# A change to a kernel

A Trainium2 kernel in Tile for eight cores. Each change is traced through the code before it is run; then its result is given, and at the end why.

## The inputs

From the reference program:

~~~python
kernel_name = 'mk_flamingo_gated_d1_seqx_r4_e72141'
~~~

The reference program's inputs, by name, type and shape, before any split over the cores:

~~~text
x: bfloat16 [8, 512, 256]
ctx_512: bfloat16 [8, 1601, 128]
g_xattn: bfloat16 [1]
g_ffn: bfloat16 [1]
L0_xattn_Wk: bfloat16 [256, 256]
L0_xattn_bk: bfloat16 [256]
L0_xattn_Wq: bfloat16 [256, 256]
L0_xattn_bq: bfloat16 [256]
L0_xattn_Wv: bfloat16 [256, 256]
L0_xattn_bv: bfloat16 [256]
L0_xattn_Wck: bfloat16 [128, 256]
L0_xattn_bck: bfloat16 [256]
L0_xattn_Wcq: bfloat16 [256, 256]
L0_xattn_bcq: bfloat16 [256]
L0_xattn_Wcv: bfloat16 [128, 256]
L0_xattn_bcv: bfloat16 [256]
L0_xattn_Wp: bfloat16 [256, 256]
L0_xattn_bp: bfloat16 [256]
L0_ffn_router_W: bfloat16 [2, 256, 6]
L0_ffn_router_b: bfloat16 [2, 6]
L0_ffn_gate_bias: bfloat16 [2, 6]
L0_ffn_exp_Wup: bfloat16 [6, 256, 256]
L0_ffn_exp_bup: bfloat16 [6, 256]
L0_ffn_exp_Wg: bfloat16 [6, 256, 256]
L0_ffn_exp_bg: bfloat16 [6, 256]
L0_ffn_exp_Wdown: bfloat16 [6, 256, 256]
L0_ffn_exp_bdown: bfloat16 [6, 256]
L0_ffn_share_Wup: bfloat16 [256, 512]
L0_ffn_share_bup: bfloat16 [512]
L0_ffn_share_Wg: bfloat16 [256, 256]
L0_ffn_share_bg: bfloat16 [256]
L0_ffn_share_Wdown: bfloat16 [256, 256]
L0_ffn_share_bdown: bfloat16 [256]
L0_ffn_norm_w: bfloat16 [2, 256]
~~~

## The kernel

This version passes the check below. Parts that the changes do not touch are left out, as marked.

~~~python
import concourse.bass as bass
from concourse import mybir
BF = mybir.dt.bfloat16
F32 = mybir.dt.float32
I32 = mybir.dt.int32
H16 = mybir.dt.float16
F32R = mybir.dt.float32r
AF = mybir.ActivationFunctionType
OP = mybir.AluOpType
AX = mybir.AxisListType
PSUM = bass.MemoryType.PSUM
T = 512
NK = 1601
NKT = 13
SAFE2 = (60.0 / 0.25) ** 2
H = 16
E = 6
def input_shard_spec():
    b = ("core_a", "core_b", "hbm")
    return {"x": (b, None, None), "ctx_512": (b, None, None)}
def kernel(tc, ins, outs):
    nc = tc.nc
    out = outs[0]
    ctxs = []
    def pool(**kw):
        c = tc.tile_pool(**kw)
        p = c.__enter__()
        ctxs.append(c)
        return p
    cst = pool(name="cst", bufs=1)
    wrk = pool(name="wrk", bufs=2)
    pp = pool(name="pp", bufs=5)
    ps_s = pool(name="ps_s", bufs=2, space=PSUM)
    ps_a = pool(name="ps_a", bufs=2, space=PSUM)
    ps_m = pool(name="ps_m", bufs=2, space=PSUM)
    def mm_tile(shape, dt=F32):
        return ps_m.tile(shape, dt, name="mm", tag="mm")
    ident = cst.tile([128, 128], BF, name="ident")
    nc.gpsimd.memset(ident[:], 0.0)
    nc.gpsimd.affine_select(out=ident[:], in_=ident[:], compare_op=OP.not_equal, fill=1.0, base=0,
                            pattern=[[-1, 128]], channel_multiplier=1)
    rows1 = cst.tile([8, 128], BF, name="rows1")
    ctx_sb = cst.tile([128, NKT, 128], BF, name="ctx_sb")
    nc.vector.memset(ctx_sb[:, 12, :], 0.0)
    identh = cst.tile([128, 128], H16, name="identh")
    nc.gpsimd.memset(identh[:], 0.0)
    nc.gpsimd.affine_select(out=identh[:], in_=identh[:], compare_op=OP.not_equal, fill=1.0, base=0,
                            pattern=[[-1, 128]], channel_multiplier=1)
    ones_r = cst.tile([1, 128], H16, name="ones_r")
    nc.vector.memset(ones_r[:], 1.0)
    zrow = cst.tile([1, 512], BF, name="zrow")
    nc.vector.memset(zrow[:], 0.0)
    blk = cst.tile([128, 8], F32, name="blk")
    nc.vector.tensor_reduce(blk[:], ident[:].rearrange("p (a b) -> p a b", b=16), op=OP.add, axis=AX.X)
    blkw = cst.tile([128, 216], BF, name="blkw")
    nc.gpsimd.memset(blkw[:], 0.0)
    ones32 = cst.tile([32, 128], BF, name="ones32")
    nc.vector.memset(ones32[:], 1.0)
    x_sb = cst.tile([128, 4, 256], BF, name="x_sb")
# ... lines 60 to 62 left out
    def load_w(name, rows=256, cols=256, eng=None):
        t = cst.tile([128, rows // 128, cols], BF, name="w_" + name)
        (eng or nc.sync).dma_start(out=t[:], in_=ins[name][:, :].rearrange("(c p) n -> p c n", p=128))
        return t
# ... lines 67 to 81 left out
    rows2 = cst.tile([34, 128], BF, name="rows2")
# ... lines 83 to 89 left out
    bprow = cst.tile([1, 256], BF, name="bprow")
    ld(out=bprow[:], in_=ins["L0_xattn_bp"][:].unsqueeze(0))
    bdn = cst.tile([8, 256], BF, name="bdn")
# ... lines 93 to 95 left out
    gts = cst.tile([128, 2], BF, name="gts")
    ld(out=gts[:, 0:1], in_=ins["g_xattn"][:].partition_broadcast(128))
    ld(out=gts[:, 1:2], in_=ins["g_ffn"][:].partition_broadcast(128))
    rbb = cst.tile([128, 2, 2, 6], BF, name="rbb")
    ld(out=rbb[:, :, 0, :], in_=ins["L0_ffn_router_b"][:, :].partition_broadcast(128))
    ld(out=rbb[:, :, 1, :], in_=ins["L0_ffn_gate_bias"][:, :].partition_broadcast(128))
    nwb = cst.tile([128, 2, 256], BF, name="nwb")
    ld(out=nwb[:], in_=ins["L0_ffn_norm_w"][:, :].partition_broadcast(128))
    rw = cst.tile([128, 2, 2, 6], BF, name="rw")
# ... lines 105 to 107 left out
    bqk = cst.tile([128, 8], F32, name="bqk")
    nc.vector.tensor_copy(bqk[:], pt[:, 0:8])
    mhalf = cst.tile([128, 2], F32, name="mhalf")
    nc.gpsimd.memset(mhalf[:], -0.5)
    def rsqrt(dst, src, n, tag):
        if tag != "m":
            nc.gpsimd.tensor_tensor(dst, src, mhalf[:, 0:n], op=OP.pow)
            return
        hb = wrk.tile([128, n], F32, name="rs_h", tag="rs_h" + tag)
        nc.vector.tensor_scalar(hb[:], src, -0.5, None, op0=OP.mult)
        i = wrk.tile([128, n], I32, name="rs_i", tag="rs_i" + tag)
        nc.vector.tensor_scalar(i[:], src.bitcast(I32), 1, None, op0=OP.logical_shift_right)
        nc.vector.tensor_scalar(i[:], i[:], -1.0, float(0x5F3759DF), op0=OP.mult, op1=OP.add)
        y = i[:].bitcast(F32)
        for it in range(2):
            t = wrk.tile([128, n], F32, name="rs_t", tag="rs_t" + tag)
            nc.vector.tensor_tensor(t[:], y, y, op=OP.mult)
            nc.vector.tensor_tensor(t[:], t[:], hb[:], op=OP.mult)
            o = dst if it == 1 else wrk.tile([128, n], F32, name="rs_y", tag="rs_y" + tag)[:]
            nc.vector.scalar_tensor_tensor(o, t[:], 1.5, y, op0=OP.add, op1=OP.mult)
            y = o
    def layernorm(dsts, srcs, tag):
        n = len(srcs)
        mv = wrk.tile([128, n, 2], F32, name="ln_mv", tag="ln_mv" + tag)
        for i in range(n):
            st = wrk.tile([128, 6], F32, name="ln_st", tag="ln_st")
            nc.vector.bn_stats(st[:], srcs[i])
            nc.vector.bn_aggr(mv[:, i, :], st[:])
        ve = wrk.tile([128, n], F32, name="ln_ve", tag="ln_ve" + tag)
        nc.vector.tensor_scalar(ve[:], mv[:, :, 1], 1e-5, None, op0=OP.add)
        r = wrk.tile([128, n], F32, name="ln_r", tag="ln_r" + tag)
        rsqrt(r[:], ve[:], n, tag)
        for i in range(n):
            nc.vector.tensor_scalar(dsts[i], srcs[i], mv[:, i, 0:1], r[:, i:i + 1], op0=OP.subtract, op1=OP.mult)
    xn = cst.tile([128, 4, 256], H16, name="xn")
    xnT = cst.tile([128, 2, T], H16, name="xnT")
    def ln_half(ch, eng):
        ts = range(2 * ch, 2 * ch + 2)
        layernorm([xn[:, t, :] for t in ts], [x_sb[:, t, :] for t in ts], "a")
        ptx = mm_tile([128, 2, 256], H16)
        for c in range(2):
            for u, t in enumerate(ts):
                nc.tensor.transpose(ptx[:, c, 128 * u:128 * u + 128], xn[:, t, 128 * c:128 * c + 128], identh[:])
        eng(xnT[:, :, 256 * ch:256 * ch + 256], ptx[:])
    ctxT = cst.tile([128, NKT * 128], BF, name="ctxT")
    def ctx_t(q, eng):
        n = 4 if q < 3 else 1
        ptx = mm_tile([128, 512], BF)
        for t in range(n):
            nc.tensor.transpose(ptx[:, 128 * t:128 * t + 128], ctx_sb[:, 4 * q + t, :], ident[:])
        eng(ctxT[:, 512 * q:512 * q + 128 * n], ptx[:, 0:128 * n])
    ctx_t(0, nc.scalar.copy)
    ln_half(0, nc.vector.tensor_copy)
    identf = cst.tile([128, 128], F32, name="identf")
    nc.gpsimd.tensor_copy(identf[:], identh[:])
    nc.gpsimd.tensor_copy(blkw[:, 104:112], blk[:])
    def vec_bias(dst, src, col):
        nc.vector.tensor_scalar(dst, src, bqk[:, col:col + 1], None, op0=OP.add)
    def act_bias(dst, src, col):
        nc.scalar.activation(dst, src, AF.Identity, bias=bqk[:, col:col + 1])
    qz = {k: [cst.tile([128, 2, 8, 256], H16, name=f"qz{k}{G}", tag=f"qz{k}{G}") for G in range(2)] for k in "sc"}
    kT = {"s": [cst.tile([128, T], H16, name=f"kT{G}") for G in range(2)],
          "c": [cst.tile([128, NKT * 128], H16, name=f"ckT{G}") for G in range(2)]}
    for G in range(2):
        nc.gpsimd.memset(kT["c"][G][:, NK:], 0.0)
    vS = cst.tile([128, 4, H, 17], H16, name="vS")
    vC = cst.tile([128, NKT, H, 17], H16, name="vC")
    nc.gpsimd.memset(vS[:, :, :, 16], 1.0)
    nc.gpsimd.memset(vC[:, :, :, 16], 1.0)
    qraw = {k: [cst.tile([128, T], H16, name=f"q{k}{G}") for G in range(2)] for k in "sc"}
    def proj_x(w, G, ch, bi, dst, evac=None):
        p = mm_tile([128, 256])
        for c in range(2):
            nc.tensor.matmul(p[:], w[:, c, 128 * G:128 * G + 128], xnT[:, c, 256 * ch:256 * ch + 256],
                             start=(c == 0), stop=(c == 1))
        (evac or vec_bias)(dst[:, 256 * ch:256 * ch + 256], p[:], bi + G)
    def proj_q(kind, G, ch, evac=None):
        w, bi = (wq, 0) if kind == "s" else (wcq, 2)
        proj_x(w, G, ch, bi, qraw[kind][G], evac)
    def mask_q(kind, G, ch, heads):
        for h in heads:
            nc.vector.tensor_scalar(qz[kind][G][:, ch, h, :], qraw[kind][G][:, 256 * ch:256 * ch + 256],
                                    blk[:, h:h + 1], None, op0=OP.mult)
    def proj_k(G, ch, evac=None):
        proj_x(wk, G, ch, 4, kT["s"][G], evac)
    def proj_ck(G, q, evac=None):
        n = 512 if q < 3 else NK - 1536
        p = mm_tile([128, 512])
        nc.tensor.matmul(p[:, 0:n], wck[:, 0, 128 * G:128 * G + 128], ctxT[:, 512 * q:512 * q + n], start=True, stop=True)
        (evac or vec_bias)(kT["c"][G][:, 512 * q:512 * q + n], p[:, 0:n], 6 + G)
    def proj_vs(ch):
        t = 2 * ch
        p = mm_tile([128, 2, 256])
        for u in range(2):
            for c in range(2):
                nc.tensor.matmul(p[:, u, :], xnT[:, c, 128 * (t + u):128 * (t + u) + 128], wv[:, c, :],
                                 start=(c == 0), stop=(c == 1))
        nc.vector.tensor_copy(vS[:, t:t + 2, :, 0:16], p[:].rearrange("p t (h d) -> p t h d", d=16))
    def proj_vc(t):
        m = min(2, NKT - t)
        p = mm_tile([128, 2, 256])
        for u in range(m):
            nc.tensor.matmul(p[:, u, :], ctxT[:, 128 * (t + u):128 * (t + u) + 128], wcv[:, 0, :], start=True, stop=True)
        nc.vector.tensor_copy(vC[:, t:t + m, :, 0:16], p[:, 0:m, :].rearrange("p t (h d) -> p t h d", d=16))
# ... lines 212 to 226 left out
    def need_pv(kind, kt):
        if kind == "c" and kt % 2 == 0:
            proj_vc(kt)
        elif kind == "s" and kt == 0:
            proj_vs(0)
    flag_i = cst.tile([1, 1], I32, name="flag_i")
    flag_v = []
    def phase_a_fill():
# ... lines 235 to 274 left out
        for i in range(npc + 2):
            if i < npc:
                sq = wrk.tile([128, 512], BF, name="sq", tag="sq", bufs=3)
# ... lines 278 to 288 left out
        nm = wrk.tile([8 * npc, 1], F32, name="nm", tag="nm", bufs=1)
        nc.vector.tensor_reduce(nm[:], pn[:], op=OP.max, axis=AX.X)
        yield
        yield
        p = mm_tile([1, 8 * npc])
        nc.tensor.matmul(p[:], nm[:], identf[0:8 * npc, 0:8 * npc], start=True, stop=True)
        yield
        row = wrk.tile([1, 14, 8], F32, name="nrow", tag="nrow", bufs=1)
        nc.vector.tensor_copy(row[:, 0:npc, :].rearrange("p a b -> p (a b)"), p[:])
        for i in (8, 10, 12):
            nc.vector.tensor_tensor(row[:, 6:8, :], row[:, 6:8, :], row[:, i:i + 2, :], op=OP.max)
        nc.vector.tensor_tensor(row[:, 0:4, :], row[:, 0:4, :], row[:, 4:8, :], op=OP.mult)
        f1 = wrk.tile([1, 2], BF, name="f1", tag="f1", bufs=1)
        f2 = wrk.tile([1, 1], F32, name="f2", tag="f2", bufs=1)
        nc.vector.tensor_reduce(f2[:], row[:, 0:4, :], op=OP.max, axis=AX.XY)
        nc.vector.tensor_scalar(f2[:], f2[:], SAFE2, None, op0=OP.is_le)
        nc.vector.tensor_scalar(f1[:, 0:1], f2[:], -1.0, 1.0, op0=OP.mult, op1=OP.add)
        nc.vector.tensor_copy(flag_i[:], f1[:, 0:1])
        yield
        yield
        yield
        with tc.high_priority():
            flag_v.append(nc.values_load(flag_i[0:1, 0:1], min_val=0, max_val=1))
        yield
    bff = cst.tile([128, 34], F32, name="bff")
    bfh = cst.tile([128, 34], F32, name="bfh")
    brow = cst.tile([1, 256], H16, name="brow")
    tg = cst.tile([128, 2], F32, name="tg")
    rwf = cst.tile([128, 2, 2, 6], F32, name="rwf")
    def ffn_prep():
        pt = mm_tile([128, 64], BF)
        nc.tensor.transpose(pt[:, 0:34], rows2[:], ident[0:34, 0:34])
        nc.vector.tensor_copy(bff[:], pt[:, 0:34])
        nc.vector.tensor_scalar(bfh[:], bff[:], 0.5, None, op0=OP.mult)
        yield
        bvs = cst.tile([128, 2], H16, name="bvs")
        nc.vector.tensor_tensor(bvs[:], bff[:, 30:32], bff[:, 32:34], op=OP.add)
        pb = mm_tile([1, 256])
        for c in range(2):
            nc.tensor.matmul(pb[:], bvs[:, c:c + 1], wp[:, c, :], start=(c == 0), stop=(c == 1))
        nc.vector.tensor_tensor(brow[:], pb[:], bprow[:], op=OP.add)
        yield
        nc.scalar.activation(tg[:], gts[:], AF.Tanh)
        nc.gpsimd.tensor_copy(rwf[:], rw[:])
        yield
    def tile_r(name, cols=256):
        return cst.tile([128, 2, cols], F32R, name="w_" + name)
    def load_r(t, name, e=None):
        src = ins[name][:, :] if e is None else ins[name][e, :, :]
        nc.gpsimd.tensor_copy(t[0:1, 0, 0:1], kT["c"][0][0:1, 0:1])
        nc.gpsimd.dma_start(out=t[:], in_=src.rearrange("(c p) n -> p c n", p=128))
    swup = tile_r("swup", 512)
    swg = tile_r("swg")
# ... lines 342 to 344 left out
    for n in ("Wup", "Wg", "Wdown"):
        ew[n] = [cst.tile([128, 2, 256], F32R, name=f"e{n}{e}") for e in range(E)]
    sel = cst.tile([8, 8, 128], H16, name="sel")
    def weight_loads():
        load_r(swup, "L0_ffn_share_Wup")
        yield
        load_r(swg, "L0_ffn_share_Wg")
        yield
        load_r(swd, "L0_ffn_share_Wdown")
        yield
        for e in range(E):
            for n in ("Wup", "Wg", "Wdown"):
                load_r(ew[n][e], "L0_ffn_exp_" + n, e)
                yield
            if e == 0:
                nc.gpsimd.tensor_scalar(swdh[:], swd[:].bitcast(F32), 0.5, None, op0=OP.mult)
                nc.gpsimd.memset(sel[:], 0.0)
                nc.gpsimd.affine_select(out=sel[:], in_=sel[:], compare_op=OP.not_equal, fill=1.0, base=0,
                                        pattern=[[-1, 8], [0, 128]], channel_multiplier=1)
                yield
    every = cst.tile([128, 8, 512], BF, name="every")
    def attention(chs, ys, mT=None, first=False, last_acc=None, deferred=None):
        W, nt = 256, 2
# ... lines 368 to 380 left out
        def scores(i):
# ... lines 382 to 384 left out
            sc = ps_s.tile([128, 4, 256], F32, name="sc", tag="sc")
# ... lines 386 to 390 left out
            else:
                for j in range(4):
                    r = 16 * (kind == "c") + 4 * g + j
                    mrow = wrk.tile([32, 256], BF, name="mrow", tag="mrow")
# ... lines 395 to 398 left out
        def exps(i):
            ch, g, b0, b1, kind, kt, qs, w = items[i]
            q0 = 256 * ch
            sc = scs.pop(i)
            p = pp.tile([128, 4, 256], BF, name="p", tag="p")
            nc.scalar.activation(p[:, :, 0:w], sc[:, :, 0:w], AF.Exp, scale=0.25)
            if kind == "s" and kt * 128 >= q0:
                nc.gpsimd.affine_select(out=p[:, :, 0:128], in_=p[:, :, 0:128],
                                        pattern=[[0, 4], [1, 128]], base=0, channel_multiplier=-1,
                                        compare_op=OP.is_ge, fill=0.0)
            return p
        def pv(i, p):
# ... lines 411 to 414 left out
            elif b0:
                at = ps_a.tile([128, 512], F32, name="acc", tag="acc")
# ... lines 417 to 419 left out
            if b0:
                nc.tensor.matmul(at[:, 0:ncol], zrow[:, 0:128], zrow[:, 0:ncol],
                                 start=True, stop=False, skip_group_check=True)
            acc = at[:, 0:ncol].rearrange("p (a b c d) -> p a b c d", a=nt, b=2, c=4)
            rows = 65 if (kind == "c" and kt == 12) else 128
            v = vS if kind == "s" else vC
            for j in range(4):
                for u in range(w // 128):
                    qt = (qs - q0) // 128 + u
                    nc.tensor.matmul(acc[:, qt, 0 if kind == "s" else 1, j, :],
                                     p[0:rows, j, 128 * u:128 * u + 128],
                                     v[0:rows, kt, 4 * g + j, :],
                                     start=False, stop=False, skip_group_check=True)
            y = ys[ch]
            def finish():
                rc = wrk.tile([128, nt * 8], F32, name="rc", tag="rc")
                af = acc.rearrange("p a b c d -> p (a b c) d")
                nc.vector.reciprocal(rc[:], af[:, :, 16])
                ym = wrk.tile([128, nt, 2, 64], F32, name="ym", tag="ym")
                nc.vector.tensor_tensor(ym[:].rearrange("p a b (c d) -> p (a b c) d", d=16), af[:, :, 0:16],
                                        rc[:].unsqueeze(2).to_broadcast([128, nt * 8, 16]), op=OP.mult)
                nc.gpsimd.tensor_tensor(y[:, :, 64 * g:64 * g + 64], ym[:, :, 0, :], ym[:, :, 1, :], op=OP.add)
            if b1:
                if ch == 1 and g == 3:
                    if deferred is not None:
                        deferred.extend([finish, at])
                else:
                    finish()
        def prep(fn, i):
            if first and 0 <= i < n0:
                fn(items[i][4], items[i][5])
# ... lines 451 to 467 left out
    def row_max():
        mT = cst.tile([32, T], BF, name="mT")
        for qt in range(4):
            m = wrk.tile([128, 32], F32, name="mx", tag="mx", bufs=1)
            for h in range(16):
                G = h // 8
                lq = {k: qz[k][G][:, qt // 2, h % 8, 128 * (qt % 2):128 * (qt % 2) + 128] for k in "sc"}
                n = 128 * qt + 128
                sc = ps_s.tile([128, 4, 256], F32, name="sc", tag="sc")
                s1 = sc[:].rearrange("p a b -> p (a b)")
                nc.tensor.matmul(s1[:, 0:n], lq["s"], kT["s"][G][:, 0:n], start=True, stop=True)
                st = wrk.tile([128, 512], F32, name="mst", tag="yz", bufs=1)
                nc.vector.tensor_copy(st[:, 0:n], s1[:, 0:n])
                nc.gpsimd.affine_select(out=st[:, n - 128:n], in_=st[:, n - 128:n], pattern=[[-1, 128]], base=0,
                                        channel_multiplier=1, compare_op=OP.is_ge, fill=-3.0e38)
                nc.vector.tensor_reduce(m[:, h:h + 1], st[:, 0:n], op=OP.max, axis=AX.X)
                mc = wrk.tile([128, 4], F32, name="mxc", tag="mxc")
                for q in range(4):
                    nq = 512 if q < 3 else NK - 1536
                    if q % 2 == 0:
                        sc = ps_s.tile([128, 4, 256], F32, name="sc", tag="sc")
                        s1 = sc[:].rearrange("p a b -> p (a b)")
                    o = 512 * (q % 2)
                    nc.tensor.matmul(s1[:, o:o + nq], lq["c"], kT["c"][G][:, 512 * q:512 * q + nq], start=True, stop=True)
                    nc.vector.tensor_reduce(mc[:, q:q + 1], s1[:, o:o + nq], op=OP.max, axis=AX.X)
                nc.vector.tensor_reduce(m[:, 16 + h:17 + h], mc[:], op=OP.max, axis=AX.X)
            mb = wrk.tile([128, 32], BF, name="mxb", tag="mxb", bufs=1)
            nc.vector.tensor_scalar(mb[:], m[:], -1.0, None, op0=OP.mult)
            pm = mm_tile([32, 128], BF)
            nc.tensor.transpose(pm[:], mb[:], ident[:])
            nc.vector.tensor_copy(mT[:, 128 * qt:128 * qt + 128], pm[:])
        return mT
    def attn_post(q0, y, res, tail):
        W, nt = 256, 2
        yT = wrk.tile([128, 2, W], H16, name="yT", tag="yT")
        pty = mm_tile([128, 2, W], H16)
        for u in range(nt):
            for c in range(2):
                nc.tensor.transpose(pty[:, c, 128 * u:128 * u + 128], y[:, u, 128 * c:128 * c + 128], identh[:])
        nc.vector.tensor_copy(yT[:], pty[:])
        yield
        yield
        x1 = wrk.tile([128, nt, 256], F32, name="x1", tag="x1")
        for u in range(nt):
            po = mm_tile([128, 256])
            for c in range(2):
                nc.tensor.matmul(po[:], yT[:, c, 128 * u:128 * u + 128], wp[:, c, :], start=(c == 0), stop=False)
            nc.tensor.matmul(po[:], ones_r[:], brow[:], start=False, stop=True)
            nc.vector.scalar_tensor_tensor(x1[:, u, :], po[:], tg[:, 0:1], x_sb[:, q0 // 128 + u, :],
                                           op0=OP.mult, op1=OP.add)
        yield
        xf = wrk.tile([128, nt, 256], F32, name="xf", tag="xf")
        layernorm([xf[:, u, :] for u in range(nt)], [x1[:, u, :] for u in range(nt)], "b" if tail else "m")
        res.append((x1, xf))
        for _ in range(4):
            yield
    def to_T(xf, W):
        nt = W // 128
        xfT = wrk.tile([128, 2, W], F32, name="xfT", tag="xfT", bufs=1)
        xfR = wrk.tile([128, 2, W], F32R, name="xfR", tag="xfR", bufs=1)
        ptx = mm_tile([128, 2, W])
        for u in range(nt):
            for c in range(2):
                nc.tensor.transpose(ptx[:, c, 128 * u:128 * u + 128], xf[:, u, 128 * c:128 * c + 128], identf[:])
        nc.vector.tensor_copy(xfR[:], ptx[:])
        nc.scalar.copy(xfT[:], ptx[:])
        return xfT, xfR
    def ffn(x1, xf, q0, W, ob, tail):
        nt = W // 128
        for j in range(2):
            hbs, hws, pgts, avs = {}, {}, {}, {}
            wT = wrk.tile([8, W], H16, name="wT", tag="wT")
            wB = wrk.tile([128, E, W], H16, name="wB", tag="wB", bufs=1)
            wb = wrk.tile([128, nt, 8], H16, name="wb", tag="wb")
            xfT, xfR = to_T(xf, W)
            z = ps_a.tile([128, nt, 256], F32, name="z", tag="acc")
            nc.tensor.matmul(z[:].rearrange("p a b -> p (a b)"), zrow[:, 0:128], zrow[:, 0:nt * 256],
                             start=True, stop=False, skip_group_check=True)
            yield
            yield
            def router():
                pg = mm_tile([128, nt, 8])
                for u in range(nt):
                    for c in range(2):
                        nc.tensor.matmul(pg[:, u, 0:6], xfT[:, c, 128 * u:128 * u + 128], rwf[:, j, c, :],
                                         start=(c == 0), stop=(c == 1))
                gb = wrk.tile([128, nt, 2, 8], F32, name="gb", tag="gb")
                nc.vector.memset(gb[:, :, :, 6:8], -1e30)
                nc.vector.tensor_tensor(gb[:, :, 0, 0:6], pg[:, :, 0:6],
                                        rbb[:, j, 0, :].unsqueeze(1).to_broadcast([128, nt, 6]), op=OP.add)
                nc.vector.tensor_tensor(gb[:, :, 1, 0:6], gb[:, :, 0, 0:6],
                                        rbb[:, j, 1, :].unsqueeze(1).to_broadcast([128, nt, 6]), op=OP.add)
                m8 = wrk.tile([128, nt, 8], F32, name="m8", tag="m8")
                selw = wrk.tile([128, nt, 6], F32, name="selw", tag="selw")
                gm = wrk.tile([128, nt, 6], F32, name="gm", tag="gm")
                sm = wrk.tile([128, nt], F32, name="sm", tag="sm")
                for u in range(nt):
                    nc.vector.max(m8[:, u, :], gb[:, u, 1, :])
                for u in range(nt):
                    nc.vector.tensor_scalar(selw[:, u, :], gb[:, u, 1, 0:6], m8[:, u, 1:2], 0.5, op0=OP.is_ge, op1=OP.mult)
                nc.vector.tensor_tensor(gm[:], selw[:], gb[:, :, 0, 0:6], op=OP.mult)
                nc.vector.tensor_reduce(sm[:], gm[:], op=OP.add, axis=AX.X)
                nc.vector.tensor_tensor(gm[:], gb[:, :, 0, 0:6], sm[:].unsqueeze(2).to_broadcast([128, nt, 6]), op=OP.subtract)
                nc.scalar.activation(gm[:], gm[:], AF.Tanh)
                nc.vector.scalar_tensor_tensor(wb[:, :, 0:6], gm[:], 1.0, selw[:], op0=OP.add, op1=OP.mult)
                nc.vector.memset(wb[:, :, 6:8], 1.0)
            def router_t():
                ptw = mm_tile([8, W], H16)
                for u in range(nt):
                    nc.tensor.transpose(ptw[:, 128 * u:128 * u + 128], wb[:, u, :], identh[:])
                nc.vector.tensor_copy(wT[:], ptw[:])
            def spread(e):
                pw = mm_tile([128, 2, W])
                for u in range(2):
                    nc.tensor.matmul(pw[:, u, :], sel[:, e + u, :], wT[:], start=True, stop=True)
                if tail:
                    nc.scalar.copy(wB[:, e:e + 2, :], pw[:])
                else:
                    nc.vector.tensor_scalar(wB[:, e:e + 2, :], pw[:], 0.5, None, op0=OP.mult)
            def bias_down():
                for u in range(nt):
                    nc.tensor.matmul(z[:, u, :], wT[:, 128 * u:128 * u + 128], bdn[:], start=False, stop=False,
                                     skip_group_check=True)
            def wsel(e):
                if e < E:
                    return (lambda hc, ic: ew["Wup"][e][:, hc, 128 * ic:128 * ic + 128],
                            lambda ic, jc: ew["Wg"][e][:, ic, 128 * jc:128 * jc + 128],
                            lambda ic: ew["Wdown"][e][:, ic, :], 2 * e, 12 + 2 * e)
                q = e - E
                return (lambda hc, ic: swup[:, hc, 256 * q + 128 * ic:256 * q + 128 * ic + 128],
                        lambda ic, jc: swg[:, ic, 128 * jc:128 * jc + 128],
                        lambda ic: (swd if tail else swdh)[:, ic, :], 24 + 2 * q, 28)
            def up_(e):
                up, gw, dn, bu, bg = wsel(e)
                if tail:
                    sct = ps_s.tile([128, 4, 256], F32, name="sc", tag="sc")
                    ph = sct[:, 0:2, :]
                    pgts[e] = sct[:, 2:4, :]
                else:
                    ph = mm_tile([128, 2, W])[:]
                for ic in range(2):
                    for hc in range(2):
                        nc.tensor.matmul(ph[:, ic, :], up(hc, ic), xfR[:, hc, :], start=(hc == 0), stop=(hc == 1))
                hb = wrk.tile([128, 2, W], F32R, name="hb", tag="hb", bufs=3)
                for ic in range(2):
                    if tail and (e >= E or ic == 1):
                        nc.scalar.activation(hb[:, ic, :], ph[:, ic, :], AF.Identity, bias=bff[:, bu + ic:bu + ic + 1])
                    else:
                        nc.vector.tensor_scalar(hb[:, ic, :], ph[:, ic, :], bff[:, bu + ic:bu + ic + 1], None, op0=OP.add)
                hbs[e] = hb
                if e < E:
                    hw = wrk.tile([128, 2, W], F32, name="gh", tag="gh", bufs=3)
                    nc.gpsimd.tensor_tensor(hw[:], hb[:].bitcast(F32), wB[:, e, :].unsqueeze(1).to_broadcast([128, 2, W]),
                                            op=OP.mult)
                    hws[e] = hw
            def gate_(e):
                up, gw, dn, bu, bg = wsel(e)
                hb = hbs.pop(e)
                pgt = pgts.pop(e) if tail else mm_tile([128, 2, W])[:]
                for jc in range(2):
                    for ic in range(2):
                        nc.tensor.matmul(pgt[:, jc, :], gw(ic, jc), hb[:, ic, :], start=(ic == 0), stop=(ic == 1))
                sg = wrk.tile([128, 2, W], F32, name="sg", tag="sg", bufs=2)
                av = wrk.tile([128, 2, W], F32R, name="av", tag="av", bufs=3)
                if tail:
                    for jc in range(2):
                        nc.scalar.activation(sg[:, jc, :], pgt[:, jc, :], AF.Silu, bias=bff[:, bg + jc:bg + jc + 1])
                    nc.vector.tensor_tensor(av[:], sg[:], hws.pop(e)[:] if e < E else hb[:].bitcast(F32), op=OP.mult)
                else:
                    hw = hws.pop(e) if e < E else wrk.tile([128, 2, W], F32, name="gh", tag="gh", bufs=3)
                    hsrc = hw[:] if e < E else hb[:].bitcast(F32)
                    for jc in range(2):
                        nc.scalar.activation(sg[:, jc, :], pgt[:, jc, :], AF.Tanh, bias=bfh[:, bg + jc:bg + jc + 1], scale=0.5)
                        nc.vector.scalar_tensor_tensor(hw[:, jc, :], pgt[:, jc, :], bff[:, bg + jc:bg + jc + 1],
                                                       hsrc[:, jc, :], op0=OP.add, op1=OP.mult)
                    nc.vector.scalar_tensor_tensor(av[:], sg[:], 1.0, hw[:], op0=OP.add, op1=OP.mult)
                avs[e] = av
            def down_(e):
                up, gw, dn, bu, bg = wsel(e)
                av = avs.pop(e)
                for u in range(nt):
                    for ic in range(2):
                        nc.tensor.matmul(z[:, u, :], av[:, ic, 128 * u:128 * u + 128], dn(ic), start=False,
                                         stop=False, skip_group_check=True)
            plan = ("U6 R U7 G6 - G7 W D6 - P0 D7 U0 P2 U1 G0 P4 U2 G1 - D0 U3 G2 D1 U4 G3 D2 U5 G4 D3 - G5 D4 B - D5"
                    if tail else
                    "U6 R - G6 U7 - - G7 - W P0 D6 U0 P2 - U1 G0 D7 P4 U2 G1 - D0 U3 G2 - D1 U4 G3 - D2 U5 G4 - D3 G5 - B D4 - - D5")
            for op in plan.split():
                n = int(op[1:]) if len(op) > 1 else 0
                {"U": lambda: up_(n), "G": lambda: gate_(n), "D": lambda: down_(n), "R": router, "W": router_t,
                 "P": lambda: spread(n), "B": bias_down, "-": lambda: None}[op[0]]()
                yield
            yz = wrk.tile([128, nt, 256], F32, name="yz", tag="yz", bufs=1)
            mv = wrk.tile([128, nt, 2], F32, name="rm_mv", tag="rm_mv")
            for u in range(nt):
                nc.vector.tensor_tensor(yz[:, u, :], z[:, u, :], xf[:, u, :], op=OP.add)
                st = wrk.tile([128, 6], F32, name="rm_st", tag="rm_st")
                nc.vector.bn_stats(st[:], yz[:, u, :])
                nc.vector.bn_aggr(mv[:, u, :], st[:])
            ms = wrk.tile([128, nt], F32, name="ms", tag="ms")
            nc.vector.tensor_tensor(ms[:], mv[:, :, 0], mv[:, :, 0], op=OP.mult)
            nc.vector.scalar_tensor_tensor(ms[:], ms[:], 1e-6, mv[:, :, 1], op0=OP.add, op1=OP.add)
            r = wrk.tile([128, nt], F32, name="rm_r", tag="rm_r")
            rsqrt(r[:], ms[:], nt, "c" if tail else "m")
            xf = wrk.tile([128, nt, 256], F32, name="xf2", tag=f"xf2{j}", bufs=1)
            for u in range(nt):
                nc.vector.scalar_tensor_tensor(xf[:, u, :], yz[:, u, :], r[:, u:u + 1], nwb[:, j, :],
                                               op0=OP.mult, op1=OP.mult)
            for _ in range(5):
                yield
        for u in range(nt):
            nc.vector.scalar_tensor_tensor(ob[:, 256 * u:256 * u + 256], xf[:, u, :], tg[:, 1:2], x1[:, u, :],
                                           op0=OP.mult, op1=OP.add)
    def gather(ob, q0, W):
        nt = W // 128
        ev = (cst.tile([128, 8, 512], BF, name="every0", tag="qzc0") if q0 == 0 else every)[:]
        with tc.collective(replica_groups=[list(range(8))], shared_outs=[ev], sems=1) as cc:
            (recv,) = cc.sems
            cc.remote_dma_broadcast_einops(ev, ob[:], remote_sem=recv, repeat="R p f -> S p R f")
            cc.wait_inc(recv, 16, acquire=[ev])
        for b in range(8):
            nc.sync.dma_start(out=out[b, q0:q0 + W, :].rearrange("(u p) c -> p u c", p=128),
                              in_=ev[:, b, :].rearrange("p (u c) -> p u c", c=256))
    def weave(main, *fills):
        fills = [[g, ratio, -ratio * start] for g, ratio, start in fills]
        for _ in main:
            for f in fills:
                if f[0] is None:
                    continue
                f[2] += f[1]
                while f[2] >= 1.0 and f[0] is not None:
                    f[2] -= 1.0
                    try:
                        next(f[0])
                    except StopIteration:
                        f[0] = None
        for f in fills:
            if f[0] is not None:
                for _ in f[0]:
                    pass
    def chain(*gs):
        for g in gs:
            yield from g
    r = []
    obs = [cst.tile([128, 512], BF, name=f"ob{i}") for i in range(2)]
    y0 = cst.tile([128, 2, 256], H16, name="y0")
    y1 = cst.tile([128, 2, 256], H16, name="y1")
    def post_ffn():
        yield
        yield from attn_post(0, y0, r, False)
        yield from ffn(r[0][0], r[0][1], 0, 256, obs[0], False)
    PE, POOL = mybir.EngineType.PE, mybir.EngineType.Pool
    fin = []
    ys = [y0, y1]
    with tc.manual_schedule(engines={PE}):
        weave(attention([0, 1], ys, first=True, deferred=fin), (ffn_prep(), 0.2, 30), (phase_a_fill(), 0.8, 6),
              (weight_loads(), 0.6, 3), (post_ffn(), 1.7, 61))
    with tc.If(flag_v[0] > 0, preferred_fallthrough_block=True):
        mT = row_max()
        for _ in attention([0], ys, mT):
            pass
        rs = []
        for _ in attn_post(0, y0, rs, True):
            pass
        for _ in ffn(rs[0][0], rs[0][1], 0, 256, obs[0], True):
            pass
        for _ in attention([1], ys, mT, last_acc=fin[1]):
            pass
    warm = wrk.tile([128, 1], F32, name="warm", tag="warm", bufs=1)
    nc.scalar.activation(warm[:], tg[:, 0:1], AF.Silu)
    with tc.manual_schedule(engines={POOL}):
        fin[0]()
        for _ in attn_post(256, y1, r, True):
            pass
        for i, _ in enumerate(ffn(r[1][0], r[1][1], 256, 256, obs[1], True)):
            if i == 36:
                gather(obs[0], 0, 256)
    gather(obs[1], 256, 256)
    for c in reversed(ctxs):
        c.__exit__(None, None, None)
~~~

## The check

Each version is built for the chip and then run in the instruction-level simulator with its race detector on. The run must end, and the outputs must be finite and agree with the reference within bounds. A version can fail by a data race, a semaphore race, a deadlock, NaN or inf, wrong values, a read of memory that it has not written, or a refusal by the build. The simulator fills memory that was never written with NaN and refuses most reads of bytes that still belong to an earlier tile. Tile gives a tile its slot at its first write; tiles of one tag take their slots in the order in which the code first writes them, while other ready work may be reordered; a deadlock over slots is found when the kernel is built.

## Change 1, to the kernel above

~~~diff
--- before.py
+++ after.py
@@ -48,6 +48,8 @@
                             pattern=[[-1, 128]], channel_multiplier=1)
     ones_r = cst.tile([1, 128], H16, name="ones_r")
     nc.vector.memset(ones_r[:], 1.0)
+    zfull = cst.tile([128, 512], BF, name="zfull")
+    nc.gpsimd.memset(zfull[:], 0.0)
     zrow = cst.tile([1, 512], BF, name="zrow")
     nc.vector.memset(zrow[:], 0.0)
     blk = cst.tile([128, 8], F32, name="blk")
@@ -126,7 +128,7 @@
             o = dst if it == 1 else wrk.tile([128, n], F32, name="rs_y", tag="rs_y" + tag)[:]
             nc.vector.scalar_tensor_tensor(o, t[:], 1.5, y, op0=OP.add, op1=OP.mult)
             y = o
-    def layernorm(dsts, srcs, tag):
+    def layernorm(dsts, srcs, tag, zero=None):
         n = len(srcs)
         mv = wrk.tile([128, n, 2], F32, name="ln_mv", tag="ln_mv" + tag)
         for i in range(n):
@@ -134,7 +136,10 @@
             nc.vector.bn_stats(st[:], srcs[i])
             nc.vector.bn_aggr(mv[:, i, :], st[:])
         ve = wrk.tile([128, n], F32, name="ln_ve", tag="ln_ve" + tag)
-        nc.vector.tensor_scalar(ve[:], mv[:, :, 1], 1e-5, None, op0=OP.add)
+        if zero is None:
+            nc.vector.tensor_scalar(ve[:], mv[:, :, 1], 1e-5, None, op0=OP.add)
+        else:
+            nc.vector.tensor_scalar(ve[:], mv[:, :, 1], 1e-5, zero, op0=OP.add, op1=OP.add)
         r = wrk.tile([128, n], F32, name="ln_r", tag="ln_r" + tag)
         rsqrt(r[:], ve[:], n, tag)
         for i in range(n):
@@ -307,19 +312,22 @@
         yield
         yield
         yield
-        with tc.high_priority():
+        ET = mybir.EngineType
+        with tc.manual_schedule(engines={ET.PE, ET.DVE, ET.Activation}):
             flag_v.append(nc.values_load(flag_i[0:1, 0:1], min_val=0, max_val=1))
+            nc.vector.tensor_copy(rwf[:], rw[:])
+            nc.scalar.activation(bfh[:], bff[:], AF.Copy, scale=0.5)
         yield
     bff = cst.tile([128, 34], F32, name="bff")
     bfh = cst.tile([128, 34], F32, name="bfh")
     brow = cst.tile([1, 256], H16, name="brow")
     tg = cst.tile([128, 2], F32, name="tg")
-    rwf = cst.tile([128, 2, 2, 6], F32, name="rwf")
+    rwf = cst.tile([128, 2, 2, 6], F32R, name="rwf")
     def ffn_prep():
         pt = mm_tile([128, 64], BF)
         nc.tensor.transpose(pt[:, 0:34], rows2[:], ident[0:34, 0:34])
         nc.vector.tensor_copy(bff[:], pt[:, 0:34])
-        nc.vector.tensor_scalar(bfh[:], bff[:], 0.5, None, op0=OP.mult)
+        nc.scalar.activation(tg[:], gts[:], AF.Tanh)
         yield
         bvs = cst.tile([128, 2], H16, name="bvs")
         nc.vector.tensor_tensor(bvs[:], bff[:, 30:32], bff[:, 32:34], op=OP.add)
@@ -327,9 +335,6 @@
         for c in range(2):
             nc.tensor.matmul(pb[:], bvs[:, c:c + 1], wp[:, c, :], start=(c == 0), stop=(c == 1))
         nc.vector.tensor_tensor(brow[:], pb[:], bprow[:], op=OP.add)
-        yield
-        nc.scalar.activation(tg[:], gts[:], AF.Tanh)
-        nc.gpsimd.tensor_copy(rwf[:], rw[:])
         yield
     def tile_r(name, cols=256):
         return cst.tile([128, 2, cols], F32R, name="w_" + name)
@@ -434,10 +439,12 @@
             def finish():
                 rc = wrk.tile([128, nt * 8], F32, name="rc", tag="rc")
                 af = acc.rearrange("p a b c d -> p (a b c) d")
-                nc.vector.reciprocal(rc[:], af[:, :, 16])
+                with tc.high_priority():
+                    nc.vector.reciprocal(rc[:], af[:, :, 16])
                 ym = wrk.tile([128, nt, 2, 64], F32, name="ym", tag="ym")
-                nc.vector.tensor_tensor(ym[:].rearrange("p a b (c d) -> p (a b c) d", d=16), af[:, :, 0:16],
-                                        rc[:].unsqueeze(2).to_broadcast([128, nt * 8, 16]), op=OP.mult)
+                with tc.high_priority():
+                    nc.vector.tensor_tensor(ym[:].rearrange("p a b (c d) -> p (a b c) d", d=16), af[:, :, 0:16],
+                                            rc[:].unsqueeze(2).to_broadcast([128, nt * 8, 16]), op=OP.mult)
                 nc.gpsimd.tensor_tensor(y[:, :, 64 * g:64 * g + 64], ym[:, :, 0, :], ym[:, :, 1, :], op=OP.add)
             if b1:
                 if ch == 1 and g == 3:
@@ -497,7 +504,7 @@
             nc.tensor.transpose(pm[:], mb[:], ident[:])
             nc.vector.tensor_copy(mT[:, 128 * qt:128 * qt + 128], pm[:])
         return mT
-    def attn_post(q0, y, res, tail):
+    def attn_post(q0, y, res, tail, zero=None):
         W, nt = 256, 2
         yT = wrk.tile([128, 2, W], H16, name="yT", tag="yT")
         pty = mm_tile([128, 2, W], H16)
@@ -517,20 +524,20 @@
                                            op0=OP.mult, op1=OP.add)
         yield
         xf = wrk.tile([128, nt, 256], F32, name="xf", tag="xf")
-        layernorm([xf[:, u, :] for u in range(nt)], [x1[:, u, :] for u in range(nt)], "b" if tail else "m")
+        layernorm([xf[:, u, :] for u in range(nt)], [x1[:, u, :] for u in range(nt)], "b" if tail else "m", zero)
         res.append((x1, xf))
         for _ in range(4):
             yield
     def to_T(xf, W):
         nt = W // 128
-        xfT = wrk.tile([128, 2, W], F32, name="xfT", tag="xfT", bufs=1)
+        xfT = wrk.tile([128, 2, W], F32R, name="xfT", tag="xfT", bufs=1)
         xfR = wrk.tile([128, 2, W], F32R, name="xfR", tag="xfR", bufs=1)
         ptx = mm_tile([128, 2, W])
         for u in range(nt):
             for c in range(2):
                 nc.tensor.transpose(ptx[:, c, 128 * u:128 * u + 128], xf[:, u, 128 * c:128 * c + 128], identf[:])
         nc.vector.tensor_copy(xfR[:], ptx[:])
-        nc.scalar.copy(xfT[:], ptx[:])
+        nc.vector.tensor_tensor(xfT[:], ptx[:], xfR[:].bitcast(F32), op=OP.subtract)
         return xfT, xfR
     def ffn(x1, xf, q0, W, ob, tail):
         nt = W // 128
@@ -539,18 +546,24 @@
             wT = wrk.tile([8, W], H16, name="wT", tag="wT")
             wB = wrk.tile([128, E, W], H16, name="wB", tag="wB", bufs=1)
             wb = wrk.tile([128, nt, 8], H16, name="wb", tag="wb")
-            xfT, xfR = to_T(xf, W)
             z = ps_a.tile([128, nt, 256], F32, name="z", tag="acc")
             nc.tensor.matmul(z[:].rearrange("p a b -> p (a b)"), zrow[:, 0:128], zrow[:, 0:nt * 256],
                              start=True, stop=False, skip_group_check=True)
+            if tail:
+                for _ in range(12):
+                    nc.tensor.matmul(z[:].rearrange("p a b -> p (a b)"), zfull[:, 0:128], zfull[:], start=False, stop=False,
+                                     skip_group_check=True)
+            xfT, xfR = to_T(xf, W)
+            yield
             yield
             yield
             def router():
                 pg = mm_tile([128, nt, 8])
                 for u in range(nt):
-                    for c in range(2):
-                        nc.tensor.matmul(pg[:, u, 0:6], xfT[:, c, 128 * u:128 * u + 128], rwf[:, j, c, :],
-                                         start=(c == 0), stop=(c == 1))
+                    for i in range(4):
+                        xs, c = (xfR, xfT)[i // 2], i % 2
+                        nc.tensor.matmul(pg[:, u, 0:6], xs[:, c, 128 * u:128 * u + 128], rwf[:, j, c, :],
+                                         start=(i == 0), stop=(i == 3))
                 gb = wrk.tile([128, nt, 2, 8], F32, name="gb", tag="gb")
                 nc.vector.memset(gb[:, :, :, 6:8], -1e30)
                 nc.vector.tensor_tensor(gb[:, :, 0, 0:6], pg[:, :, 0:6],
@@ -600,15 +613,14 @@
             def up_(e):
                 up, gw, dn, bu, bg = wsel(e)
                 if tail:
-                    sct = ps_s.tile([128, 4, 256], F32, name="sc", tag="sc")
-                    ph = sct[:, 0:2, :]
-                    pgts[e] = sct[:, 2:4, :]
-                else:
-                    ph = mm_tile([128, 2, W])[:]
+                    if e % 2 == 0:
+                        sct = ps_s.tile([128, 4, 256], F32, name="sc", tag="sc")
+                        pgts[e], pgts[e + 1] = sct[:, 0:2, :], sct[:, 2:4, :]
+                ph = mm_tile([128, 2, W])[:]
                 for ic in range(2):
                     for hc in range(2):
                         nc.tensor.matmul(ph[:, ic, :], up(hc, ic), xfR[:, hc, :], start=(hc == 0), stop=(hc == 1))
-                hb = wrk.tile([128, 2, W], F32R, name="hb", tag="hb", bufs=3)
+                hb = wrk.tile([128, 2, W], F32R, name="hb", tag="hb", bufs=4)
                 for ic in range(2):
                     if tail and (e >= E or ic == 1):
                         nc.scalar.activation(hb[:, ic, :], ph[:, ic, :], AF.Identity, bias=bff[:, bu + ic:bu + ic + 1])
@@ -616,7 +628,8 @@
                         nc.vector.tensor_scalar(hb[:, ic, :], ph[:, ic, :], bff[:, bu + ic:bu + ic + 1], None, op0=OP.add)
                 hbs[e] = hb
                 if e < E:
-                    hw = wrk.tile([128, 2, W], F32, name="gh", tag="gh", bufs=3)
+                    hw = (pp.tile([128, 2, W], F32, name="hw", tag="p") if tail else
+                          wrk.tile([128, 2, W], F32, name="gh", tag="gh", bufs=2))
                     nc.gpsimd.tensor_tensor(hw[:], hb[:].bitcast(F32), wB[:, e, :].unsqueeze(1).to_broadcast([128, 2, W]),
                                             op=OP.mult)
                     hws[e] = hw
@@ -627,14 +640,15 @@
                 for jc in range(2):
                     for ic in range(2):
                         nc.tensor.matmul(pgt[:, jc, :], gw(ic, jc), hb[:, ic, :], start=(ic == 0), stop=(ic == 1))
-                sg = wrk.tile([128, 2, W], F32, name="sg", tag="sg", bufs=2)
+                sg = (pp.tile([128, 2, W], F32, name="sgt", tag="p") if tail else
+                      wrk.tile([128, 2, W], F32, name="sg", tag="sg", bufs=2))
                 av = wrk.tile([128, 2, W], F32R, name="av", tag="av", bufs=3)
                 if tail:
                     for jc in range(2):
                         nc.scalar.activation(sg[:, jc, :], pgt[:, jc, :], AF.Silu, bias=bff[:, bg + jc:bg + jc + 1])
                     nc.vector.tensor_tensor(av[:], sg[:], hws.pop(e)[:] if e < E else hb[:].bitcast(F32), op=OP.mult)
                 else:
-                    hw = hws.pop(e) if e < E else wrk.tile([128, 2, W], F32, name="gh", tag="gh", bufs=3)
+                    hw = hws.pop(e) if e < E else wrk.tile([128, 2, W], F32, name="gh", tag="gh", bufs=2)
                     hsrc = hw[:] if e < E else hb[:].bitcast(F32)
                     for jc in range(2):
                         nc.scalar.activation(sg[:, jc, :], pgt[:, jc, :], AF.Tanh, bias=bfh[:, bg + jc:bg + jc + 1], scale=0.5)
@@ -649,13 +663,15 @@
                     for ic in range(2):
                         nc.tensor.matmul(z[:, u, :], av[:, ic, 128 * u:128 * u + 128], dn(ic), start=False,
                                          stop=False, skip_group_check=True)
-            plan = ("U6 R U7 G6 - G7 W D6 - P0 D7 U0 P2 U1 G0 P4 U2 G1 - D0 U3 G2 D1 U4 G3 D2 U5 G4 D3 - G5 D4 B - D5"
-                    if tail else
-                    "U6 R - G6 U7 - - G7 - W P0 D6 U0 P2 - U1 G0 D7 P4 U2 G1 - D0 U3 G2 - D1 U4 G3 - D2 U5 G4 - D3 G5 - B D4 - - D5")
+            plan = ("X X X U6 U7 R G6 G7 X X U0 D6 W D7 P0 P2 U1 P4 G0 U2 G1 U3 D0 G2 U4 D1 G3 U5 D2 G4 D3 G5 D4 B D5" if tail else
+                    "U6 R - G6 U7 - - G7 - W P0 D6 U0 P2 - U1 D7 G0 P4 U2 G1 - U3 D0 G2 - U4 D1 G3 - U5 D2 G4 - D3 G5 - B D4 - - - D5")
+            zb = z[:].rearrange("p a b -> p (a b)")
+            def warm_():
+                nc.tensor.matmul(zb, zfull[:, 0:128], zfull[:], start=False, stop=False, skip_group_check=True)
             for op in plan.split():
                 n = int(op[1:]) if len(op) > 1 else 0
                 {"U": lambda: up_(n), "G": lambda: gate_(n), "D": lambda: down_(n), "R": router, "W": router_t,
-                 "P": lambda: spread(n), "B": bias_down, "-": lambda: None}[op[0]]()
+                 "P": lambda: spread(n), "B": bias_down, "X": warm_, "-": lambda: None}[op[0]]()
                 yield
             yz = wrk.tile([128, nt, 256], F32, name="yz", tag="yz", bufs=1)
             mv = wrk.tile([128, nt, 2], F32, name="rm_mv", tag="rm_mv")
@@ -673,7 +689,7 @@
             for u in range(nt):
                 nc.vector.scalar_tensor_tensor(xf[:, u, :], yz[:, u, :], r[:, u:u + 1], nwb[:, j, :],
                                                op0=OP.mult, op1=OP.mult)
-            for _ in range(5):
+            for _ in range(7):
                 yield
         for u in range(nt):
             nc.vector.scalar_tensor_tensor(ob[:, 256 * u:256 * u + 256], xf[:, u, :], tg[:, 1:2], x1[:, u, :],
@@ -721,7 +737,7 @@
     ys = [y0, y1]
     with tc.manual_schedule(engines={PE}):
         weave(attention([0, 1], ys, first=True, deferred=fin), (ffn_prep(), 0.2, 30), (phase_a_fill(), 0.8, 6),
-              (weight_loads(), 0.6, 3), (post_ffn(), 1.7, 61))
+              (weight_loads(), 0.6, 3), (post_ffn(), 1.8, 61))
     with tc.If(flag_v[0] > 0, preferred_fallthrough_block=True):
         mT = row_max()
         for _ in attention([0], ys, mT):
@@ -734,13 +750,13 @@
         for _ in attention([1], ys, mT, last_acc=fin[1]):
             pass
     warm = wrk.tile([128, 1], F32, name="warm", tag="warm", bufs=1)
-    nc.scalar.activation(warm[:], tg[:, 0:1], AF.Silu)
-    with tc.manual_schedule(engines={POOL}):
+    nc.scalar.activation(warm[:], zfull[:, 0:1], AF.Silu)
+    with tc.manual_schedule(engines={PE, POOL}):
         fin[0]()
-        for _ in attn_post(256, y1, r, True):
+        for _ in attn_post(256, y1, r, True, warm[:, 0:1]):
             pass
         for i, _ in enumerate(ffn(r[1][0], r[1][1], 256, 256, obs[1], True)):
-            if i == 36:
+            if i == 46:
                 gather(obs[0], 0, 256)
     gather(obs[1], 256, 256)
     for c in reversed(ctxs):
~~~

### Trace

1. Diff, in order.
 - `zfull` [128, 512] BF, memset on Pool.
 - `layernorm` takes `zero`, a second scalar of the `ve` add.
 - `phase_a_fill`: `values_load` goes under a nested manual schedule. The writes of `rwf` (now F32R) and `bfh` move there from `ffn_prep`, and `tg` moves one step earlier.
 - `finish`: two Vector instructions get high priority.
 - `to_T`: `xfT` becomes an F32R residual, `ptx` minus `xfR`.
 - `ffn`: `z` is written before `to_T`, the tail adds 12 zero matmuls, and there is one more yield.
 - `router`: four matmuls per `u`.
 - `up_`: `ph` is always from tag `mm`, and one `sc` tile serves an even/odd pair. `hb` gets 4 bufs. In the tail `hw` comes from `pp` tag `p`; elsewhere `gh` drops to 2 bufs.
 - `gate_`: the tail's `sg` comes from tag `p`.
 - Both plan strings are new, with op `X` added. The last yields go from 5 to 7 and a ratio from 1.7 to 1.8.
 - `warm` reads `zfull`; the tail is manual on PE and Pool; the gather is at i == 46.

2. `zfull` and `warm`: `nc.gpsimd.memset(zfull[:], 0.0)` covers all of [128, 512] before any read. `warm` is Silu(0) = 0 on 128 partitions, F32 [128, 1]. Vector reads it as a per-partition scalar beside the immediate 1e-5, a form the Trainium skill's VectorE page describes. In the If call `zero` is None, so `warm` is not read before it is written.

3. `bfh` and `rwf`: do writers precede readers? `bfh` reads `bff`, which `ffn_prep` writes in its first step, near trip 35 (0.2 × 5 = 1). The block in `phase_a_fill` follows a loop of npc + 2 = 16 trips; `row` has 14 groups, filled by `npc`. With the printed yields, the block is at about step 23 or later, trip 35 or later, plus whatever lines 235 to 274 yield. Those lines are left out, so the exact trip is not decidable. The first reader of `rwf` is the non-tail router, about step 13 of `post_ffn`, trip 69, which leaves room. This is a margin, not a shown fault.

4. `to_T` and `router`: `ptx` is the only PSUM input of the subtract, and `xfR` is written by the preceding copy. `xfR` plus the residual `xfT` restores the value. The group on `pg[:, u, 0:6]` starts at i = 0 and stops at i = 3. The groups for u = 0 and 1 share a bank but run one after the other, so the second start clears only the bits of a finished group.

5. `z`: the first zrow matmul has `start=True` over 512 columns; the 12 zero matmuls and `X` add zero with `start=False`. Later `D` and `B` steps accumulate. The sum is unchanged. `z` takes an `acc` slot; in the main tail at most the previous `z` or the deferred accumulator holds the other, and both are read by earlier code.

6. `sc` pair, tail: U6 makes the tile for 6 and 7, and `pgts[7]` exists at G7. Tile gives the slot at the first write, so at G6, then G0, G2 and G4. G2's pair reuses the slot of 6 and 7, read by Silu after G7, earlier in the order. G4's reuses that of 0 and 1, after G1. Each half, [128, 2, 256] F32, is 2048 bytes, one bank. No cycle appears.

7. Tag `p`: a slot is 4 × 256 × 2 = 2048 bytes; `hw` and `sgt` are 2 × 256 × 4 = 2048 bytes. Five slots against a few live pairs suffice.

8. Now the tail plan by hand: "X X X U6 U7 R G6 G7 X X U0 D6 W D7 P0 P2 U1 P4 G0 …". `W` is at position 13, after `R` at 6, so `wb` is written. `P0` is at 15, after `W`, so `wT` is written. Does each `U` with e < 6 find its routing weights? U1 is at 17, after P0 (0, 1); U2 at 20 follows P2; U4 at 25 and U5 at 28 follow P4. U0 is at position 11, before P0 at 15.

9. Does U0 read `wB` itself? `up_(0)` runs `nc.gpsimd.tensor_tensor(hw[:], hb[:].bitcast(F32), wB[:, e, :].unsqueeze(1)…)` under `if e < E`, with e = 0. The multiply stayed in `up_`; the diff changes only where `hw` is allocated. The only writers of `wB` are `nc.scalar.copy(wB[:, e:e + 2, :], pw[:])` in the tail and the `tensor_scalar` beside it, both in `spread`. `wB` is made anew by `wrk.tile(…, tag="wB", bufs=1)` in each j of each `ffn` call, so rows 0 and 1 from an earlier call belong to another tile.

10. Could scheduling put the write first? Dependencies follow the traced order: the read in U0 comes first, so P0's write is ordered after it, not before. In the old tail, `P0 D7 U0` had the write first. In the new one nothing has written this tile when U0 reads it. Its first write, at which it gets a slot, comes four plan steps later. This holds for j = 0 and j = 1, and for the If body as well as the main tail.

11. The non-tail plan for contrast: `W P0 D6 U0 P2 - U1 D7 G0 P4 U2 G1 - U3 D0 G2 - U4`. Every `U` follows its `P`. `gh` with 2 bufs: U0, U1, G0, U2, G1, U3, G2 keeps at most two live, as each is released by its gate's `av`; G6 and G7 allocate before U0. `hb` with 4 bufs is enough.

12. Gather: a tail j has 3 + 35 + 7 = 45 yields, so i == 46 falls in j = 1's opening, once, and below 90. `obs[0]` was written long before.

13. Weighing: the trip of `bfh` against `bff` depends on unseen lines and is only possible. The read of `wB[:, 0, :]` in U0 before `spread(0)` is certain on every schedule, in straight-line Python. The forecast is a read of a tile that nothing has written; a less likely form is a build that stops because the tile has no slot or because the read and the write wait on each other.

Verdict before the run: it reads memory that it has not written, or goes out of bounds (chance of passing: 4 in 100).

### Result

The version read memory that it had not written, or went out of bounds.

~~~text
concourse.bass_interp.WorkerFailure: Worker process crashed during simulation: 1 (exit code 1), 2 (exit code 1), 3 (exit code 1), 4 (exit code 1), 5 (exit code 1), 6 (exit code 1), 7 (exit code 1), 8 (exit code 1)
Worker 1 raised RuntimeError: Attempt to read data for sbuf tensor wB_8387 (id: 1282) accessed memory that's potentially conflicting with
- wB_2240 (line 547, id: 290)
~~~

## Trying a fix

Steps 8 to 10 found it: `wB_8387` is a tail's routing-weight tile, which U0 multiplies by before P0 writes it. The bytes still carry `wB_2240`, made at line 547 by another pass through `ffn`. The message does not say which tail call failed. The plan string alone has to put `U0` behind `P0`.

~~~diff
--- before.py
+++ after.py
@@ -664,5 +664,5 @@
                         nc.tensor.matmul(z[:, u, :], av[:, ic, 128 * u:128 * u + 128], dn(ic), start=False,
                                          stop=False, skip_group_check=True)
-            plan = ("X X X U6 U7 R G6 G7 X X U0 D6 W D7 P0 P2 U1 P4 G0 U2 G1 U3 D0 G2 U4 D1 G3 U5 D2 G4 D3 G5 D4 B D5" if tail else
+            plan = ("X X X U6 U7 R G6 G7 X X D6 W D7 P0 U0 P2 U1 P4 G0 U2 G1 U3 D0 G2 U4 D1 G3 U5 D2 G4 D3 G5 D4 B D5" if tail else
                     "U6 R - G6 U7 - - G7 - W P0 D6 U0 P2 - U1 D7 G0 P4 U2 G1 - U3 D0 G2 - U4 D1 G3 - U5 D2 G4 - D3 G5 - B D4 - - - D5")
             zb = z[:].rearrange("p a b -> p (a b)")
~~~

U0 now reads rows 0 and 1 of `wB` after `spread(0)` wrote them, for both j and in the If body. The plan keeps 35 steps, so the gather at i == 46 stays put. Slot orders of `hb`, `sc` and `p` are unchanged; in `mm`, U0's tile comes later and is still evacuated at once. What remains is the unseen trip of `bfh` against `bff`, and any fault in the tail that the crash hid. Chance of passing: 85 in 100.

The patched version passed the check.

The run confirms that U0 behind P0 ends the failing read; the patched version was not run on a chip. It cures the fault: by the code, U0's multiply now uses this tile's own row 0 in both j and both tail calls. The text before the run is wrong where it says that U0 reads rows 0 and 1: `wB[:, e, :]` with e = 0 is row 0 alone, and row 1 is read by U1. The rest of the change stays. The other plan has each P before its U, so nothing else needs mending there.

## Why change 1 failed

Step 10 has the order right. The deciding rule, that the simulator refuses most reads of bytes that still belong to an earlier tile, comes from the check's description, and the message shows it for this read.

A chip would be harmed (not run): by the code, expert 0 would be scaled by another tile's bytes, since the later write in P0 cannot supply the earlier read.

The trace in hindsight. The forecast was right; steps 8 to 10 decided it.

Step 1 is false where it says "`tg` moves one step earlier": it moves from the third step of `ffn_prep` to the first, two steps.

Step 3 left a doubt that rested on the left-out lines of `phase_a_fill`. The patched version leaves the `bfh` and `rwf` lines unchanged and passes, so that doubt is settled for the check. The alternative in step 13, a stop in the build, did not occur: the failure came during simulation.

To carry over. When an op plan is reordered, list for each op every tile that its function reads, side products such as `hw` included, and check that what writes the bytes it reads comes earlier in the traced order, either in the same plan or before it. Otherwise the read meets memory that was never written or bytes that still belong to an earlier tile, whatever the number of buffers.
